# A change to a kernel

A Trainium2 kernel in raw Bass. Each change is traced through the code before it is run; then its result is given, and at the end why.

## The inputs

From the reference program:

~~~python
kernel_name = 'mk_seq_postln_d1_jaxref_r8_235fc1'
_drawn_inputs = setup_inputs
def setup_inputs(seed: int=0):
    np.random.seed(seed)
    _w = jnp.asarray
    def _L0_attn_setup():
        import jax, jax.numpy as jnp
        import numpy as np
        B, N, D, H = (4, 256, 128, 8)
        HD = D // H
        TEMPER = 1.0
        LN_EPS = 1e-05
        def _leaky(x):
            return jnp.where(x > 0, x, 0.01 * x)
        key = jax.random.key(seed)
        ks = jax.random.split(key, 6)
        return {'h': jax.random.normal(ks[0], (B, N, D), dtype=jnp.float32), 'Wl': jax.random.normal(ks[1], (D, D), dtype=jnp.float32) * D ** (-0.5), 'Wr': jax.random.normal(ks[2], (D, D), dtype=jnp.float32) * D ** (-0.5), 'att_l': jax.random.normal(ks[3], (1, HD), dtype=jnp.float32) * HD ** (-0.5), 'att_r': jax.random.normal(ks[4], (1, HD), dtype=jnp.float32) * HD ** (-0.5), 'Wf': jax.random.normal(ks[5], (D, D), dtype=jnp.float32) * D ** (-0.5), 'ln_gamma': jnp.ones((D,), dtype=jnp.float32), 'ln_beta': jnp.zeros((D,), dtype=jnp.float32)}
    _L0_attn_in = _L0_attn_setup()
    def _L0_ffn_setup():
        import jax, jax.numpy as jnp
        import numpy as np
        D_MODEL = 128
        D_HIDDEN = 512
        NUM_BANKS = 16
        NUM_SELECTED = 2
        key = jax.random.key(seed)
        ks = jax.random.split(key, 7)
        s = 0.02
        return {'tensor': jax.random.normal(ks[0], (4, 128, D_MODEL), dtype=jnp.float32), 'Wr': jax.random.normal(ks[1], (D_MODEL, NUM_BANKS), dtype=jnp.float32) * s, 'br': jnp.zeros((NUM_BANKS,), dtype=jnp.float32), 'W1': jax.random.normal(ks[2], (NUM_BANKS, D_MODEL, D_HIDDEN), dtype=jnp.float32) * s, 'b1': jnp.zeros((NUM_BANKS, D_HIDDEN), dtype=jnp.float32), 'W2': jax.random.normal(ks[3], (NUM_BANKS, D_HIDDEN, D_MODEL), dtype=jnp.float32) * s, 'b2': jnp.zeros((NUM_BANKS, D_MODEL), dtype=jnp.float32)}
    _L0_ffn_in = _L0_ffn_setup()
    _d = {'L0_attn_h': _L0_attn_in['h'], 'L0_attn_Wl': _L0_attn_in['Wl'], 'L0_attn_Wr': _L0_attn_in['Wr'], 'L0_attn_att_l': _L0_attn_in['att_l'], 'L0_attn_att_r': _L0_attn_in['att_r'], 'L0_attn_Wf': _L0_attn_in['Wf'], 'L0_attn_ln_gamma': _L0_attn_in['ln_gamma'], 'L0_attn_ln_beta': _L0_attn_in['ln_beta'], 'L0_ffn_Wr': _L0_ffn_in['Wr'], 'L0_ffn_br': _L0_ffn_in['br'], 'L0_ffn_W1': _L0_ffn_in['W1'], 'L0_ffn_b1': _L0_ffn_in['b1'], 'L0_ffn_W2': _L0_ffn_in['W2'], 'L0_ffn_b2': _L0_ffn_in['b2']}
    _x0 = _d['L0_attn_h']
    _d['L0_attn_h'] = jax.random.normal(jax.random.fold_in(jax.random.key(seed), 1), (8, 256, 128), dtype=_x0.dtype)
    del _x0
    return _d
def setup_inputs(seed=0):
    import zlib
    import numpy as np
    out = dict(_drawn_inputs(seed))
    spreads = {'L0_attn_ln_gamma': (1.0, 0.2),
     'L0_attn_ln_beta': (0.0, 0.1),
     'L0_ffn_br': (0.0, 0.619),
     'L0_ffn_b1': (0.0, 0.8),
     'L0_ffn_b2': (0.0, 0.625)}
    factors = {'L0_attn_Wl': 8.0,
     'L0_attn_att_l': 8.0,
     'L0_ffn_Wr': 3.81,
     'L0_ffn_W1': 7.143,
     'L0_ffn_W2': 5.526}
    for name, (base, spread) in spreads.items():
        noise = np.random.default_rng([zlib.crc32(name.encode()), seed]).standard_normal(out[name].shape)
        drawn = base * np.exp(spread * noise) if base else spread * noise
        out[name] = jnp.asarray(drawn.astype(out[name].dtype))
    for name, factor in factors.items():
        out[name] = (out[name] * factor).astype(out[name].dtype)
    return out
~~~

## The kernel

This version passes the check below. Parts that the changes do not touch are left out, as marked.

~~~python
import numpy as np
import concourse.bass as bass
from concourse import mybir
from contextlib import ExitStack
P = 128
B, N, D = 8, 256, 128
H, HD = 8, 16
E, F = 16, 512
TOK = B * N
NT = TOK // P
NCH = 4
TC = NT // NCH
CW = TC * P
FC = F // P
K2 = 2
Q = (TOK * K2 + E * (P - 1)) // P
LN_EPS = 1e-5
REGION = TOK + P
REG_T = REGION // P
XROWS = E * REGION + P
# ... lines 21 to 26 stand in the diff
        out[name] = (at, at + w)
        at += w
    return out, at
PCOLS0, PW0 = columns([("wr_t", D), ("wl_t", D), ("att_r", 1), ("att_l", 1)])
PCOLS, PW = columns([("wf_t", D), ("gamma", D), ("beta", D), ("gate_w", E), ("gate_b", E)])
CCOLS0, CWID0 = columns([("same_head", D), ("head_of", H), ("head_first", H)])
CCOLS, CWID = columns([("ident", P), ("before", P), ("token", NT), ("iota_e", E), ("bank_no", P), ("dump", Q), ("pad_row", 3),
                       ("region", E), ("bank_before", E * E), ("tile_floor", E * E), ("tile", 1), ("start", E),
                       ("minus_half", TC)])
def shape_constants():
# ... lines 37 to 43 left out
    put("head_of", p // HD == np.arange(H)[None])
    put("head_first", p == HD * np.arange(H)[None])
# ... lines 46 to 51 left out
    put("pad_row", np.concatenate([K2 * TOK + p, np.full_like(p, -1), np.ones_like(p)], axis=1))
    put("region", REGION * e[None])
    put("bank_before", (e[None, :] < e[:, None]).reshape(1, -1))
    put("tile_floor", np.broadcast_to(P * e[None, :], (E, E)).reshape(1, -1))
    put("tile", p)
    put("start", REG_T * e[None] + p - E * REG_T)
    put("minus_half", -0.5)
    return c0, c
def routed_block(nc, h, h_t, first_params, params, first_consts, consts, w1, w2, b1, b2, out, x_rows, y_rows):
# ... lines 61 to 64 left out
    with ctx:
        def sb(name, shape, dt=f32):
            return ctx.enter_context(nc.sbuf_tensor(name, shape, dt))
        def sem(name):
            return ctx.enter_context(nc.semaphore(name))
        par0, par, con0, con = sb("par0", [P, PW0]), sb("par", [P, PW]), sb("con0", [P, CWID0]), sb("con", [P, CWID])
        views = {}
        for t, cols in ((par0, PCOLS0), (par, PCOLS), (con0, CCOLS0), (con, CCOLS)):
            for name, (lo, hi) in cols.items():
                views[name] = t[:, lo:hi]
# ... lines 75 to 84 left out
        att_l_blk = sb("att_l_blk", [D, H])
        h_beta = sb("h_beta", [P, NT, D])
        gates = sb("gates", [P, 2, NT, E])
        gates_t = sb("gates_t", [TC * E, NCH, P])
# ... lines 89 to 93 left out
        stat = sb("stat", [D, NCH, 4])
        csum = sb("csum", [D, NCH, 2])
        statd = sb("statd", [D, 2, 4, H])
        csumd = sb("csumd", [D, 2, 2, H])
        stat_tok = sb("stat_tok", [P, 2, 4, H])
        rowmax = sb("rowmax", [P, 32])
        d0 = sb("d0", [P, 32])
        d1 = sb("d1", [P, 32])
        row = sb("row", [P, 32])
        den = sb("den", [P, 32])
        rden = sb("rden", [P, 32])
        scale = sb("scale", [P, 2, TC, H])
        g_sb = sb("g_sb", [H, 2, 2, D])
        scale_t = sb("scale_t", [H, 2, CW])
# ... lines 108 to 113 stand in the diff
        x1t = sb("x1t", [D, 2, CW])
        lg = sb("lg", [P, NT, E])
        top = sb("top", [P, NT, 8])
        topi = sb("topi", [P, NT, 8], u32)
        pick = sb("pick", [P, NT, K2, E])
        both = sb("both", [P, NT, E], bf16)
        exin = sb("exin", [P, NT, E + 1])
        exo = sb("exo", [P, NT, E + 1])
        esum = sb("esum", [P, NT])
        g12 = sb("g12", [P, NT, K2])
        rsel = sb("rsel", [P, TC, K2, E])
        rankf = sb("rankf", [P, 2, TC * K2])
        slot = sb("slot", [P, NT * K2], i32)
        pads_at = sb("pads_at", [1, E], i32)
        pad_rows = sb("pad_rows", [P, W])
        ntl = sb("ntl", [P, E])
        cmp = sb("cmp", [P, E * E])
# ... lines 131 to 150 left out
        base = h_beta
        x1 = x1_rows[:, :, 0:D]
        ya, yb, res = h_sb, ht_sb[:, :].rearrange("p (t d) -> p t d", d=D), h_beta
# ... lines 154 to 156 left out
        ps_lg, ps_rank, ps_count = ps_rt[:, 0:64], ps_rt[:, 128:208], ps_rt[:, 192:208]
        ps_tiles, ps_byq, ps_gt, ps_bias = bk[3], bk[2], bk[1], bk[5:7]
        ps_h, ps_x, ps_y = (bk[0:2], bk[2:4]), (bk[4], bk[7]), bk[5:7]
        par0_in, par_in, con0_in, con_in = sem("par0_in"), sem("par_in"), sem("con0_in"), sem("con_in")
        h_in = [sem(f"h_in{j}") for j in range(NCH)]
        ht_in = [sem(f"ht_in{j}") for j in range(NCH)]
        w_in, b_in, b2_cleared = sem("w_in"), sem("b_in"), sem("b2_cleared")
        ones_ready, blocks_ready, before_ready = sem("ones_ready"), sem("blocks_ready"), sem("before_ready")
        hbeta_ready, tags_ready = sem("hbeta_ready"), sem("tags_ready")
        dve_link, pool_link, parts_link, row_no_link = (
            sem("dve_link"), sem("pool_link"), sem("parts_link"), sem("row_no_link"))
        fr_ready, fl_ready = sem("fr_ready"), sem("fl_ready")
        low_r_ready, pos_l_ready = sem("low_r_ready"), sem("pos_l_ready")
        leaky_r_ready, leaky_l_ready = sem("leaky_r_ready"), sem("leaky_l_ready")
        sr_ready, negmax_ready, col_ready, csumd_ready = (
            sem("sr_ready"), sem("negmax_ready"), sem("col_ready"), sem("csumd_ready"))
        sl_ready, g_ready, g_copied = sem("sl_ready"), sem("g_ready"), sem("g_copied")
        d1_ready, row_ready = sem("d1_ready"), sem("row_ready")
        scale_ready, scale_t_ready, scale_t_copied = sem("scale_ready"), sem("scale_t_ready"), sem("scale_t_copied")
# ... lines 176 to 182 stand in the diff
        exin_ready, exo_ready = sem("exin_ready"), sem("exo_ready")
        slot_ready, dispatched, pads_at_ready, pads_ready, pads_out = (
            sem("slot_ready"), sem("dispatched"), sem("pads_at_ready"), sem("pads_ready"), sem("pads_out"))
        row_bank_ready, tiles_turned, tiles_ready = sem("row_bank_ready"), sem("tiles_turned"), sem("tiles_ready")
        bank_hot_ready, by_q_summed, by_q_ready = sem("bank_hot_ready"), sem("by_q_summed"), sem("by_q_ready")
        gates_ready, gates_turned, gates_t_ready, bias_ready, base_ready = (
            sem("gates_ready"), sem("gates_turned"), sem("gates_t_ready"), sem("bias_ready"), sem("base_ready"))
        x_in = [sem(f"x_in{k}") for k in range(DEPTH)]
        scattered = [sem(f"scattered{k}") for k in range(DEPTH)]
        xt_done, xt_copied, dst_ready = sem("xt_done"), sem("xt_copied"), sem("dst_ready")
        w1_ready, up_low, up_high = sem("w1_ready"), sem("up_low"), sem("up_high")
        relu_dve, relu_act = sem("relu_dve"), sem("relu_act")
        down_done, yo_ready = sem("down_done"), sem("yo_ready")
        y_in = [sem(f"y_in{j}") for j in range(NCH)]
        y1_scaled, y1_added, res_ready, out_done = sem("y1_scaled"), sem("y1_added"), sem("res_ready"), sem("out_done")
# ... lines 198 to 204 left out
        def tiles(j):
            return slice(TC * j, TC * (j + 1))
        def by_tile(a):
            return a[:, :].rearrange("p (t d) -> p t d", t=TC)
        def loop(engine, step):
            full = Q // DEPTH
            for k in range(DEPTH):
                step(k, k, 0)
            with engine.Fori(1, full) as i:
                for k in range(DEPTH):
                    step(DEPTH * i + k, k, i)
            for q in range(DEPTH * full, Q):
# ... lines 217 to 227 stand in the diff
            for j in range(NCH):
                sp.dma_start(ht_sb[:, j * CW:(j + 1) * CW], h_t[:, j * CW:(j + 1) * CW]).then_inc(ht_in[j], 16)
            for j in range(NCH):
                sp.dma_start(by_batch(h_sb, j), h_v[:, 2 * j:2 * j + 2, :]).then_inc(h_in[j], 16)
            for e in range(0, E, 4):
                sp.dma_start(w1_sb[:, e * F:(e + 4) * F], w1[:, e * F:(e + 4) * F]).then_inc(w_in, 16)
                sp.dma_start(w2_sb[:, e * F:(e + 4) * F], w2[:, e * F:(e + 4) * F]).then_inc(w_in, 16)
            sp.dma_start(b1_sb[:, :], b1[:, :]).then_inc(b_in, 16)
# ... lines 236 to 240 left out
            sp.wait_ge(pads_at_ready, 1)
            for e in range(0, E, 2):
                at = sp.value_load(pads_at[0:1, e:e + 1], min_val=e * REGION, max_val=e * REGION + TOK)
                sp.dma_start(x_rows[bass.ds(at, P), :], pad_rows[:, :]).then_inc(pads_out, 16)
            sp.wait_ge(tiles_ready, 1)
            sp.wait_ge(dispatched, 16 * NT * K2)
            sp.wait_ge(pads_out, 16 * (E + 1))
            def fetch(q, k, i):
                at = sp.value_load(tile_row[0:1, bass.ds(q, 1)], min_val=0, max_val=E * REGION)
# ... lines 250 to 252 left out
                sp.dma_start(xg[:, k, :], x_rows[bass.ds(at, P), :]).then_inc(x_in[k], 16)
# ... lines 254 to 256 left out
            for j in range(NCH):
                sp.dma_start(by_batch(ya, j), ya_v[:, 2 * j:2 * j + 2, :]).then_inc(y_in[j], 16)
                sp.dma_start(by_batch(yb, j), yb_v[:, 2 * j:2 * j + 2, :]).then_inc(y_in[j], 16)
            for j in range(NCH):
                sp.wait_ge(res_ready, j + 1)
                sp.dma_start(out_v[:, 2 * j:2 * j + 2, :], by_batch(res, j)).then_inc(out_done, 16)
            sp.wait_ge(out_done, 16 * NCH)
        @block.scalar
        def _(act):
            act.dma_start(con0[:, :], first_consts[:, :]).then_inc(con0_in, 16)
            act.dma_start(con[:, :], consts[:, :]).then_inc(con_in, 16)
            act.dma_start(par[:, :], params[:, :]).then_inc(par_in, 16)
            def project(j):
                s = j % 2
                act.wait_ge(fr_ready, j + 1)
                if j >= 2:
                    act.wait_ge(sr_ready, j - 1)
                nc.scalar.activation(leaky_r[:, s, :], ps_fr[s][:, :], ACT.Copy, scale=0.01).then_inc(low_r_ready, 1)
                act.wait_ge(fl_ready, j + 1)
                if j >= 2:
# ... lines 277 to 283 stand in the diff
                    act.wait_ge(csumd_ready, j - 1)
                for b in range(2):
                    nc.scalar.activation(col[:, s, b * N:(b + 1) * N], ps_sr[:, b * N:(b + 1) * N], ACT.Exp,
                                         bias=stat[:, j, b:b + 1],
                                         accum_out=stat[:, j, 2 + b:3 + b]).then_inc(col_ready, 1)
            def weigh(j):
                s = j % 2
                act.wait_ge(g_ready, j + 1)
                if j >= 2:
# ... lines 293 to 319 stand in the diff
                at = act.value_load(pads_at[0:1, e:e + 1], min_val=e * REGION, max_val=e * REGION + TOK)
                act.dma_start(x_rows[bass.ds(at, P), :], pad_rows[:, :]).then_inc(pads_out, 16)
            held = [act.alloc_register(f"act_bank{k}") for k in range(2)]
            def load_w1(q, k):
                act.reg_load(held[k % 2], bank[0:1, bass.ds(q, 1)])
                e = act.snap(held[k % 2], min_val=0, max_val=E - 1)
                nc.scalar.activation(w1_now[:, k % 2, :], w1_sb[:, bass.ds(e * F, F)], ACT.Copy).then_inc(w1_ready, 1)
# ... lines 327 to 340 left out
                if not known(q) or q + 1 < Q:
                    load_w1(q + 1, k + 1)
                relu_high(q, k)
            loop(act, step)
            for j in range(NCH):
                act.wait_ge(y_in[j], 32)
                for t in range(TC * j, TC * (j + 1)):
# ... lines 348 to 355 stand in the diff
            def link(ins):
                links[0] += 1
                ins.then_inc(pool_link, 1)
                pool.wait_ge(pool_link, links[0])
            nc.gpsimd.memset(ones[:, :], 1.0)
            nc.gpsimd.memset(ones_bf[:, :], 1.0).then_inc(ones_ready, 1)
            nc.gpsimd.memset(b2_sb[:, :, :], 0.0).then_inc(b2_cleared, 1)
            nc.gpsimd.memset(pad_rows[:, 0:D], 0.0)
            nc.gpsimd.memset(x1_rows[:, :, D + 2:D + 3], 0.0)
            pool.wait_ge(con_in, 16)
            nc.gpsimd.tensor_copy(pad_rows[:, D:W], views["pad_row"]).then_inc(pads_ready, 1)
# ... lines 367 to 376 stand in the diff
                pool.wait_ge(pos_l_ready, j + 1)
                nc.gpsimd.tensor_tensor(leaky_l[:, s, :], leaky_l[:, s, :], neg_l[:, s, :],
                                        ALU.subtract).then_inc(leaky_l_ready, 1)
                if j == 0:
                    pool.wait_ge(par_in, 16)
                    pool.wait_ge(con_in, 16)
                pool.wait_ge(h_in[j], 16)
                nc.gpsimd.tensor_tensor(h_beta[:, tiles(j), :], h_sb[:, tiles(j), :],
                                        views["beta"].unsqueeze(1).to_broadcast([P, TC, D]),
                                        ALU.add).then_inc(hbeta_ready, 1)
# ... lines 387 to 402 stand in the diff
                    for c in range(K2):
# ... lines 404 to 410 stand in the diff
                                             yo[:, q % DEPTH, :], None).then_inc(scattered[q % DEPTH], 16)
            for j in range(NCH):
                pool.wait_ge(y1_scaled, j + 1)
                pool.wait_ge(base_ready, j + 1)
                nc.gpsimd.tensor_tensor(ya[:, tiles(j), :], ya[:, tiles(j), :], base[:, tiles(j), :],
                                        ALU.add).then_inc(y1_added, 1)
                if j:
                    rsqrt(2, j - 1)
            rsqrt(2, NCH - 1)
        @block.vector
        def _(dve):
            links = [0]
            def link(ins):
                links[0] += 1
                ins.then_inc(dve_link, 1)
                dve.wait_ge(dve_link, links[0])
            dve.wait_ge(par0_in, 16)
            dve.wait_ge(con0_in, 16)
            nc.vector.tensor_scalar(att_r_blk[:, :], views["same_head"], views["att_r"], None, ALU.mult)
            nc.vector.tensor_scalar(att_l_blk[:, :], views["head_of"], views["att_l"], None,
                                    ALU.mult).then_inc(blocks_ready, 1)
            def project(j):
                s = j % 2
                dve.wait_ge(low_r_ready, j + 1)
                nc.vector.tensor_tensor(leaky_r[:, s, :], ps_fr[s][:, :], leaky_r[:, s, :],
                                        ALU.max).then_inc(leaky_r_ready, 1)
# ... lines 437 to 447 stand in the diff
                                                         ps_fr[s][:, b * N:(b + 1) * N], ALU.mult, ALU.mult,
                                                         accum_out=csum[:, j, b:b + 1])
                link(ins)
                if j >= 2:
                    dve.wait_ge(g_ready, j - 1)
                nc.vector.tensor_tensor(csumd[:, s, :, :], views["head_of"].unsqueeze(1).to_broadcast([D, 2, H]),
                                        csum[:, j, :].unsqueeze(2).to_broadcast([D, 2, H]), ALU.mult)
# ... lines 455 to 472 stand in the diff
                nc.vector.tensor_tensor(scale[:, s, :, :].rearrange("p t h -> p (t h)"), row[:, :], rden[:, :],
                                        ALU.mult).then_inc(scale_ready, 1)
            def moments(n, x, j):
                for t in range(TC):
                    ins = nc.vector.bn_stats(bst[:, t, :], x[:, TC * j + t, :])
# ... lines 478 to 484 stand in the diff
                nc.vector.tensor_tensor(x1[:, tiles(j), :], by_tile(ps_mix), h_sb[:, tiles(j), :],
# ... lines 486 to 498 stand in the diff
                for t in range(TC * j, TC * (j + 1)):
                    ins = nc.vector.max(top[:, t, :], lg[:, t, :])
                link(ins)
                for t in range(TC * j, TC * (j + 1)):
                    ins = nc.vector.max_index(topi[:, t, :], top[:, t, :], lg[:, t, :])
                link(ins)
                link(nc.vector.tensor_tensor(
                    pick[:, T, :, :], views["iota_e"].unsqueeze(1).unsqueeze(1).to_broadcast([P, TC, K2, E]),
                    topi[:, T, 0:K2].unsqueeze(3).to_broadcast([P, TC, K2, E]), ALU.is_equal))
                nc.vector.tensor_tensor(both[:, T, :], pick[:, T, 0, :], pick[:, T, 1, :],
                                        ALU.add).then_inc(both_ready, 1)
                nc.vector.tensor_tensor(exin[:, T, 0:E], lg[:, T, :], top[:, T, 0:1].to_broadcast([P, TC, E]),
                                        ALU.subtract)
# ... lines 512 to 543 stand in the diff
            link(nc.vector.tensor_reduce(off[:, :], by_bank(cmp), AX, ALU.add))
            nc.vector.tensor_scalar(start[:, :], off[:, :], -1.0, None, ALU.mult)
            link(nc.vector.tensor_tensor(endt[:, :], off[:, :], ntl[:, :], ALU.add))
            nc.vector.tensor_tensor(start[:, :], start[:, :], views["start"], ALU.add)
            link(nc.vector.tensor_scalar(past[:, :], endt[:, :], views["tile"], None, ALU.is_le))
            link(nc.vector.scalar_tensor_tensor(within[:, :], off[:, :], views["tile"], past[:, :], ALU.is_le,
                                                ALU.subtract))
            nc.vector.scalar_tensor_tensor(junk_e[:, 0, :], start[:, :], 1.0, within[:, :], ALU.mult, ALU.mult,
                                           accum_out=row_bank[:, 0:1])
            nc.vector.scalar_tensor_tensor(junk_e[:, 1, :], views["iota_e"], 1.0, within[:, :], ALU.mult, ALU.mult,
                                           accum_out=row_bank[:, 1:2]).then_inc(row_bank_ready, 1)
            dve.wait_ge(tiles_turned, 1)
            nc.vector.tensor_scalar(tile_row[:, :], ps_tiles[0:1, 0:Q], float(E * REG_T), float(P), ALU.add, ALU.mult)
# ... lines 557 to 561 left out
            link(nc.vector.tensor_tensor(gates[:, 0, :, :], pick[:, :, 0, :],
                                         g12[:, :, 0:1].to_broadcast([P, NT, E]), ALU.mult))
            link(nc.vector.tensor_tensor(gates[:, 1, :, :], pick[:, :, 1, :],
                                         g12[:, :, 1:2].to_broadcast([P, NT, E]), ALU.mult))
            nc.vector.tensor_tensor(gates[:, 0, :, :], gates[:, 0, :, :], gates[:, 1, :, :],
                                    ALU.add).then_inc(gates_ready, 1)
# ... lines 568 to 570 left out
            for j in range(NCH):
                dve.wait_ge(bias_ready, j + 1)
                nc.vector.tensor_tensor(base[:, tiles(j), :], by_tile(ps_bias[j % 2]), x1[:, tiles(j), :],
                                        ALU.add).then_inc(base_ready, 1)
# ... lines 575 to 577 left out
            def relu_low(q, k, c):
                if c == 0:
                    dve.wait_ge(up_low, q + 1)
                nc.vector.tensor_scalar(hid[:, k % 2, c, :], ps_h[k % 2][0][:, c * P:(c + 1) * P],
                                        by_q[:, c, bass.ds(q, 1)], 0.0, ALU.add, ALU.max).then_inc(relu_dve, 1)
# ... lines 583 to 587 left out
            def index_parts(q, k, n=2):
# ... lines 589 to 592 left out
                nc.vector.tensor_tensor(dump[:, 0:n], tag[:, :, D + 2], views["dump"][:, bass.ds(q, n)],
                                        ALU.mult).then_inc(parts_link, n)
            def index_rows(q, k, n=2):
                dve.wait_ge(parts_link, q + n)
                nc.vector.scalar_tensor_tensor(row_no[:, 0:n], first[:, 0:n], float(TOK), xg[:, k:k + n, D],
                                               ALU.mult, ALU.add).then_inc(row_no_link, n)
            def index(q, k, n=2):
                dve.wait_ge(row_no_link, q + n)
                nc.vector.tensor_tensor(dst[:, bass.ds(q, n)], row_no[:, 0:n], dump[:, 0:n],
                                        ALU.add).then_inc(dst_ready, n)
# ... lines 603 to 623 left out
            for j in range(NCH):
                dve.wait_ge(y_in[j], 32)
                dve.wait_ge(y1_added, j + 1)
                for t in range(TC * j, TC * (j + 1)):
                    ins = nc.vector.scalar_tensor_tensor(ya[:, t, :], yb[:, t, :], g12[:, t, 1:2], ya[:, t, :],
                                                         ALU.mult, ALU.add)
                link(ins)
                moments(2, ya, j)
        @block.tensor
        def _(pe):
            ident = views["ident"]
            def project(j):
                s = j % 2
                if j == 0:
                    pe.wait_ge(par0_in, 16)
                pe.wait_ge(ht_in[j], 16)
                rows = ht_sb[:, j * CW:(j + 1) * CW]
                if j >= 2:
                    pe.wait_ge(csumd_ready, j - 1)
                nc.tensor.matmul(ps_fr[s][:, :], views["wr_t"], rows, start=True, stop=True).then_inc(fr_ready, 1)
# ... lines 644 to 650 stand in the diff
                    pe.wait_ge(col_ready, 2 * j)
                pe.wait_ge(leaky_r_ready, j + 1)
                nc.tensor.matmul(ps_sr[:, :], att_r_blk[:, :], leaky_r[:, j % 2, :], start=True,
                                 stop=True).then_inc(sr_ready, 1)
            def weigh(j):
                s = j % 2
                if j == 0:
                    pe.wait_ge(ones_ready, 1)
                    pe.wait_ge(par_in, 16)
# ... lines 660 to 662 left out
                pe.wait_ge(leaky_l_ready, j + 1)
                for t in range(TC):
                    nc.tensor.matmul(ps_sl[:, H * t:H * (t + 1)], leaky_l[:, s, t * P:(t + 1) * P],
                                     att_l_blk[:, :], start=True, stop=True)
                pe.wait_ge(csumd_ready, j + 1)
                nc.tensor.matmul(ps_stat, ones[:, :], statd[:, s, :, :].rearrange("p k h -> p (k h)"), start=True,
                                 stop=True).then_inc(sl_ready, 1)
                for b in range(2):
# ... lines 671 to 677 stand in the diff
                else:
                    pe.wait_ge(y_ready, j)
                pe.wait_ge(scale_ready, j + 1)
# ... lines 681 to 704 stand in the diff
                for t in range(TC * (j + 1)):
                    lo = max(t - TC * j + 1, 0)
                    nc.tensor.matmul(ps_rank[:, E * lo:E * (TC + 1)], ones_bf[:, :],
                                     both[:, t, :].unsqueeze(1).to_broadcast([P, TC + 1 - lo, E]),
                                     start=t == 0, stop=False, skip_group_check=True)
                for t in range(TC):
# ... lines 711 to 717 stand in the diff
                                       start=True, stop=True)
            ins = nc.tensor.transpose(ps_tiles[0:E, 2 * Q:2 * Q + P], within[:, :], ident)
            ins.then_inc(tiles_turned, 1)
            pe.wait_ge(b_in, 16 * (1 + TC))
            pe.wait_ge(bank_hot_ready, 1)
            for c in range(FC + 1):
                which = b1_sb[:, c * P:(c + 1) * P] if c < FC else views["bank_no"][0:E, :]
                ins = nc.tensor.matmul(ps_byq[:, c * Q:(c + 1) * Q], which, bank_hot[:, :], start=True, stop=True)
            ins.then_inc(by_q_summed, 1)
            pe.wait_ge(gates_ready, 1)
            for j in range(NCH):
                ins = nc.tensor.transpose(ps_gt[0:TC * E, j * P:(j + 1) * P],
                                          gates[:, 0, tiles(j), :].rearrange("p t e -> p (t e)"), ident)
            ins.then_inc(gates_turned, 1)
            pe.wait_ge(gates_t_ready, 1)
            for j in range(NCH):
# ... lines 734 to 773 left out
def kernel(L0_attn_h, L0_attn_Wl, L0_attn_Wr, L0_attn_att_l, L0_attn_att_r, L0_attn_Wf, L0_attn_ln_gamma,
# ... lines 775 to 780 left out
    h, wl, wr, att_l, att_r, wf, gamma, beta, gw, gb, w1, b1, w2, b2 = a
# ... lines 782 to 784 left out
    ins = {
        "h": h,
        "h_t": h.reshape(B, P, 2, D).transpose(3, 0, 2, 1).reshape(D, TOK),
        "first_params": np.concatenate([wr.T, wl.T, np.tile(att_r.reshape(-1), H)[:, None],
                                        np.tile(att_l.reshape(-1), H)[:, None]], axis=1),
        "params": np.concatenate([wf.T, rows(gamma), rows(beta), gw, rows(gb)], axis=1),
# ... lines 791 to 797 left out
    ins = {k: np.ascontiguousarray(v) for k, v in ins.items()}
# ... lines 799 to 806 left out
~~~

## The check

Each version is built for the chip and then run in the instruction-level simulator with its race detector on. The run must end, and the outputs must be finite and agree with the reference within bounds. A version can fail by a data race, a semaphore race, a deadlock, NaN or inf, wrong values, a read of memory that it has not written, or a refusal by the build. The simulator fills memory that was never written with NaN and refuses most reads of bytes that still belong to an earlier tile.

## Change 1, to the kernel above

~~~diff
--- before.py
+++ after.py
@@ -21,6 +21,10 @@
 W = D + 3
 DEPTH = 4
 YROWS = K2 * TOK + Q * P
+STAGES = (("project", 0), ("scores", 3.5), ("factors", 5), ("weigh", 7), ("scales", 9), ("turn", 10.5), ("mix", 12),
+          ("norm1", 16), ("norm2", 20), ("turn_x1", 22), ("logits", 24), ("rank", 28), ("dispatch", 30))
+SPACING = 11
+ORDER = [(j, name) for _, j, name in sorted((SPACING * j + at, j, name) for name, at in STAGES for j in range(NCH))]
 def columns(widths):
     at, out = 0, {}
     for name, w in widths:
@@ -108,6 +112,7 @@
         bst = sb("bst", [P, TC, 6])
         mv = sb("mv", [P, 3, NCH, TC, 2])
         ve = sb("ve", [P, 3, NCH, TC])
+        negmean = sb("negmean", [P, 3, NCH, TC])
         rstd = sb("rstd", [P, 3, NCH, TC])
         shift = sb("shift", [P, 3, NCH, TC])
         x1_rows = sb("x1_rows", [P, NT, W])
@@ -176,7 +181,7 @@
         fh_ready, y_ready = sem("fh_ready"), sem("y_ready")
         mv_ready = [sem(f"mv_ready{n}") for n in range(3)]
         rstd_ready = [sem(f"rstd_ready{n}") for n in range(3)]
-        yn_ready, z_ready, x1_ready = sem("yn_ready"), sem("z_ready"), sem("x1_ready")
+        x1_low, x1_high = sem("x1_low"), sem("x1_high")
         x1t_ready, x1t_copied = sem("x1t_ready"), sem("x1t_copied")
         lg_ready, both_ready, rank_ready, rank_read = (
             sem("lg_ready"), sem("both_ready"), sem("rank_ready"), sem("rank_read"))
@@ -217,11 +222,10 @@
                 step(q, q % DEPTH, full)
         def known(q):
             return isinstance(q, int)
-        def wave(stages):
-            for r in range(NCH + len(stages) - 1):
-                for k in reversed(range(len(stages))):
-                    if stages[k] is not None and 0 <= r - k < NCH:
-                        stages[k](r - k)
+        def in_order(**parts):
+            for j, name in ORDER:
+                if name in parts:
+                    parts[name](j)
         @block.sync
         def _(sp):
             sp.dma_start(par0[:, :], first_params[:, :]).then_inc(par0_in, 16)
@@ -277,7 +281,7 @@
                     act.wait_ge(sl_ready, j - 1)
                 nc.scalar.activation(neg_l[:, s, :], ps_fl[:, :], ACT.Relu, scale=-0.01)
                 nc.scalar.activation(leaky_l[:, s, :], ps_fl[:, :], ACT.Relu).then_inc(pos_l_ready, 1)
-            def attend(j):
+            def factors(j):
                 s = j % 2
                 act.wait_ge(negmax_ready, j + 1)
                 if j >= 2:
@@ -293,27 +297,28 @@
                     act.wait_ge(fh_ready, j - 1)
                 nc.scalar.activation(g_sb[:, s, :, :].rearrange("h b d -> h (b d)"), ps_g[0:H, 0:2 * D],
                                      ACT.Copy).then_inc(g_copied, 1)
+            def scales(j):
                 act.wait_ge(d1_ready, j + 1)
                 nc.scalar.activation(row[:, :], d1[:, :], ACT.Exp).then_inc(row_ready, 1)
-            def mix(j):
+            def turn(j):
                 act.wait_ge(scale_t_ready, j + 1)
                 nc.scalar.activation(scale_t[:, j % 2, :], ps_mix[0:H, :], ACT.Copy).then_inc(scale_t_copied, 1)
-            def normalise(n, dst_, x, j, done):
+            def normalise(n, dst_, x, j, which, done):
                 act.wait_ge(rstd_ready[n], j + 1)
-                for t in range(TC):
+                for t in which:
                     ins = nc.scalar.activation(dst_[:, TC * j + t, :], x[:, TC * j + t, :], ACT.Identity,
                                                scale=rstd[:, n, j, t:t + 1], bias=shift[:, n, j, t:t + 1])
                 ins.then_inc(done, 1)
-            def norm1(j):
-                normalise(0, x1, x1, j, yn_ready)
             def norm2(j):
-                normalise(1, x1, x1, j, x1_ready)
-            def logits(j):
+                normalise(1, x1, x1, j, range(TC // 2, TC), x1_high)
+            def turn_x1(j):
                 act.wait_ge(x1t_ready, j + 1)
                 nc.scalar.activation(x1t[:, j % 2, :], ps_rt[:, :], ACT.Copy).then_inc(x1t_copied, 1)
+            def rank(j):
                 act.wait_ge(exin_ready, j + 1)
                 nc.scalar.activation(exo[:, tiles(j), :], exin[:, tiles(j), :], ACT.Exp).then_inc(exo_ready, 1)
-            wave([project, attend, weigh, mix, norm1, norm2, logits, None])
+            in_order(project=project, factors=factors, weigh=weigh, scales=scales, turn=turn, norm2=norm2,
+                     turn_x1=turn_x1, rank=rank)
             act.wait_ge(pads_ready, 1)
             act.wait_ge(pads_at_ready, 1)
             for e in range(1, E, 2):
@@ -348,8 +353,8 @@
                     ins = nc.scalar.activation(ya[:, t, :], ya[:, t, :], ACT.Copy, scale=g12[:, t, 0:1])
                 ins.then_inc(y1_scaled, 1)
                 if j:
-                    normalise(2, res, ya, j - 1, res_ready)
-            normalise(2, res, ya, NCH - 1, res_ready)
+                    normalise(2, res, ya, j - 1, range(TC), res_ready)
+            normalise(2, res, ya, NCH - 1, range(TC), res_ready)
         @block.gpsimd
         def _(pool):
             links = [0]
@@ -367,10 +372,12 @@
             nc.gpsimd.tensor_copy(x1_rows[:, :, D:D + 1], views["token"].unsqueeze(2)).then_inc(tags_ready, 1)
             def rsqrt(n, j):
                 pool.wait_ge(mv_ready[n], j + 1)
-                nc.gpsimd.tensor_scalar(shift[:, n, j, :], mv[:, n, j, :, 0], -1.0, None, ALU.mult)
-                link(nc.gpsimd.tensor_scalar(ve[:, n, j, :], mv[:, n, j, :, 1], LN_EPS, None, ALU.add))
+                if n == 0:
+                    nc.gpsimd.tensor_tensor(rstd[:, n, j, :], ve[:, n, j, :], views["minus_half"],
+                                            ALU.pow).then_inc(rstd_ready[n], 1)
+                    return
                 link(nc.gpsimd.tensor_tensor(rstd[:, n, j, :], ve[:, n, j, :], views["minus_half"], ALU.pow))
-                nc.gpsimd.tensor_tensor(shift[:, n, j, :], shift[:, n, j, :], rstd[:, n, j, :],
+                nc.gpsimd.tensor_tensor(shift[:, n, j, :], negmean[:, n, j, :], rstd[:, n, j, :],
                                         ALU.mult).then_inc(rstd_ready[n], 1)
             def project(j):
                 s = j % 2
@@ -387,16 +394,10 @@
             def mix(j):
                 rsqrt(0, j)
             def norm1(j):
-                pool.wait_ge(yn_ready, j + 1)
-                link(nc.gpsimd.tensor_tensor(x1[:, tiles(j), :], x1[:, tiles(j), :],
-                                             views["gamma"].unsqueeze(1).to_broadcast([P, TC, D]), ALU.mult))
-                pool.wait_ge(hbeta_ready, j + 1)
-                nc.gpsimd.tensor_tensor(x1[:, tiles(j), :], x1[:, tiles(j), :], h_beta[:, tiles(j), :],
-                                        ALU.add).then_inc(z_ready, 1)
-            def norm2(j):
                 rsqrt(1, j)
             def dispatch(j):
-                pool.wait_ge(x1_ready, j + 1)
+                pool.wait_ge(x1_low, j + 1)
+                pool.wait_ge(x1_high, j + 1)
                 pool.wait_ge(tags_ready, 1)
                 pool.wait_ge(slot_ready, j + 1)
                 for t in range(TC * j, TC * (j + 1)):
@@ -404,7 +405,7 @@
                         nc.gpsimd.indirect_dma_start(
                             x_rows[:, :], bass.IndirectOffsetOnAxis(ap=slot[:, K2 * t + c:K2 * t + c + 1], axis=0),
                             x1_rows[:, t, :], None).then_inc(dispatched, 16)
-            wave([project, None, None, mix, norm1, norm2, None, dispatch])
+            in_order(project=project, mix=mix, norm1=norm1, dispatch=dispatch)
             for q in range(Q):
                 pool.wait_ge(yo_ready, q + 1)
                 nc.gpsimd.indirect_dma_start(y_rows[:, :], bass.IndirectOffsetOnAxis(ap=dst[:, q:q + 1], axis=0),
@@ -437,11 +438,12 @@
                 if j == 0:
                     dve.wait_ge(con_in, 16)
                     nc.vector.tensor_copy(before_bf[:, :], views["before"]).then_inc(before_ready, 1)
-            def attend(j):
-                s = j % 2
+            def scores(j):
                 dve.wait_ge(sr_ready, j + 1)
                 nc.vector.tensor_reduce(stat[:, j, 0:2], ps_sr[:, :].rearrange("p (b n) -> p b n", b=2), AX,
                                         ALU.max, negate=True).then_inc(negmax_ready, 1)
+            def factors(j):
+                s = j % 2
                 for b in range(2):
                     dve.wait_ge(col_ready, 2 * j + b + 1)
                     ins = nc.vector.scalar_tensor_tensor(junk[:, b, :], col[:, s, b * N:(b + 1) * N], 1.0,
@@ -455,18 +457,21 @@
                 nc.vector.tensor_tensor(statd[:, s, :, :], views["head_first"].unsqueeze(1).to_broadcast([D, 4, H]),
                                         stat[:, j, :].unsqueeze(2).to_broadcast([D, 4, H]),
                                         ALU.mult).then_inc(csumd_ready, 1)
+            def by_bank(a):
+                return a[:, :].rearrange("p (e k) -> p e k", e=E)
+            def quad(a):
+                return a.rearrange("p (b u h) -> p b u h", b=2, u=2)
             def weigh(j):
                 s = j % 2
                 dve.wait_ge(sl_ready, j + 1)
                 link(nc.vector.tensor_copy(stat_tok[:, s, :, :].rearrange("p k h -> p (k h)"), ps_stat))
-                def per_tile(a):
-                    return a.unsqueeze(2).to_broadcast([P, 2, 2, H])
-                def quad(a):
-                    return a.rearrange("p (b u h) -> p b u h", b=2, u=2)
-                negr, tot = per_tile(stat_tok[:, s, 0:2, :]), per_tile(stat_tok[:, s, 2:4, :])
+                negr = stat_tok[:, s, 0:2, :].unsqueeze(2).to_broadcast([P, 2, 2, H])
                 link(nc.vector.tensor_tensor(quad(rowmax[:, :]), quad(ps_sl), negr, ALU.subtract))
                 link(nc.vector.tensor_tensor(d0[:, :], ps_sl, rowmax[:, :], ALU.subtract))
                 nc.vector.tensor_tensor(quad(d1[:, :]), quad(d0[:, :]), negr, ALU.subtract).then_inc(d1_ready, 1)
+            def scales(j):
+                s = j % 2
+                tot = stat_tok[:, s, 2:4, :].unsqueeze(2).to_broadcast([P, 2, 2, H])
                 dve.wait_ge(row_ready, j + 1)
                 link(nc.vector.tensor_tensor(quad(den[:, :]), quad(row[:, :]), tot, ALU.mult))
                 link(nc.vector.reciprocal(rden[:, :], den[:, :]))
@@ -478,7 +483,11 @@
                 link(ins)
                 for t in range(TC):
                     ins = nc.vector.bn_aggr(mv[:, n, j, t, :], bst[:, t, :])
-                ins.then_inc(mv_ready[n], 1)
+                link(ins)
+                if n:
+                    nc.vector.tensor_scalar(negmean[:, n, j, :], mv[:, n, j, :, 0], -1.0, None, ALU.mult)
+                nc.vector.tensor_scalar(ve[:, n, j, :], mv[:, n, j, :, 1], LN_EPS, None,
+                                        ALU.add).then_inc(mv_ready[n], 1)
             def mix(j):
                 dve.wait_ge(h_in[j], 16)
                 dve.wait_ge(fh_ready, j + 1)
@@ -486,13 +495,28 @@
                                         ALU.add).then_inc(y_ready, 1)
                 dve.wait_ge(y_ready, j + 1)
                 moments(0, x1, j)
+                if j == 0:
+                    dve.wait_ge(par_in, 16)
+                for t in range(TC):
+                    nc.vector.scalar_tensor_tensor(x1[:, TC * j + t, :], x1[:, TC * j + t, :], mv[:, 0, j, t, 0:1],
+                                                   views["gamma"], ALU.subtract, ALU.mult)
+            def norm1(j):
+                dve.wait_ge(hbeta_ready, j + 1)
+                dve.wait_ge(rstd_ready[0], j + 1)
+                for t in range(TC):
+                    ins = nc.vector.scalar_tensor_tensor(x1[:, TC * j + t, :], x1[:, TC * j + t, :],
+                                                         rstd[:, 0, j, t:t + 1], h_beta[:, TC * j + t, :],
+                                                         ALU.mult, ALU.add)
+                link(ins)
+                moments(1, x1, j)
             def norm2(j):
-                dve.wait_ge(z_ready, j + 1)
-                moments(1, x1, j)
+                dve.wait_ge(rstd_ready[1], j + 1)
+                for t in range(TC // 2):
+                    ins = nc.vector.tensor_scalar(x1[:, TC * j + t, :], x1[:, TC * j + t, :], mv[:, 1, j, t, 0:1],
+                                                  rstd[:, 1, j, t:t + 1], ALU.subtract, ALU.mult)
+                ins.then_inc(x1_low, 1)
             def logits(j):
                 T = tiles(j)
-                if j == 0:
-                    dve.wait_ge(par_in, 16)
                 dve.wait_ge(lg_ready, j + 1)
                 link(nc.vector.tensor_tensor(lg[:, T, :], ps_lg.rearrange("p (t e) -> p t e", t=TC),
                                              views["gate_b"].unsqueeze(1).to_broadcast([P, TC, E]), ALU.add))
@@ -512,32 +536,31 @@
                 nc.vector.tensor_tensor(exin[:, T, E:E + 1], top[:, T, 1:2], top[:, T, 0:1],
                                         ALU.subtract).then_inc(exin_ready, 1)
                 nc.vector.tensor_copy(x1_rows[:, T, D + 1:D + 2], topi[:, T, 0:1])
+            def rank(j):
+                T = tiles(j)
+                T2 = slice(TC * K2 * j, TC * K2 * (j + 1))
                 dve.wait_ge(rank_ready, j + 1)
                 nc.vector.tensor_tensor(
                     rsel[:, :, :, :], pick[:, T, :, :],
                     ps_rank[:, 0:TC * E].rearrange("p (t e) -> p t e", t=TC).unsqueeze(2)
                     .to_broadcast([P, TC, K2, E]), ALU.mult).then_inc(rank_read, 1)
-                if j == NCH - 1:
-                    nc.vector.tensor_tensor(pads_at[:, :], ps_count[0:1, :], views["region"][0:1, :],
-                                            ALU.add).then_inc(pads_at_ready, 1)
-                    link(nc.vector.tensor_tensor(by_bank(cmp), by_bank(views["tile_floor"]),
-                                                 ps_count.unsqueeze(2).to_broadcast([P, E, E]), ALU.is_lt))
-            def by_bank(a):
-                return a[:, :].rearrange("p (e k) -> p e k", e=E)
-            def place(j):
-                T = tiles(j)
-                T2 = slice(TC * K2 * j, TC * K2 * (j + 1))
                 dve.wait_ge(rank_read, j + 1)
                 ranks = rankf[:, j % 2, :]
                 link(nc.vector.tensor_reduce(ranks, rsel[:, :, :, :].rearrange("p t k e -> p (t k) e"), AX, ALU.add))
                 nc.vector.scalar_tensor_tensor(slot[:, T2].rearrange("p (t k) -> p t k", k=K2), topi[:, T, 0:K2],
                                                float(REGION), ranks.rearrange("p (t k) -> p t k", k=K2),
                                                ALU.mult, ALU.add).then_inc(slot_ready, 1)
+                if j == NCH - 1:
+                    nc.vector.tensor_tensor(pads_at[:, :], ps_count[0:1, :], views["region"][0:1, :],
+                                            ALU.add).then_inc(pads_at_ready, 1)
+                    link(nc.vector.tensor_tensor(by_bank(cmp), by_bank(views["tile_floor"]),
+                                                 ps_count.unsqueeze(2).to_broadcast([P, E, E]), ALU.is_lt))
                 dve.wait_ge(exo_ready, j + 1)
                 link(nc.vector.tensor_reduce(esum[:, T], exo[:, T, 0:E], AX, ALU.add))
                 link(nc.vector.reciprocal(g12[:, T, 0], esum[:, T]))
                 link(nc.vector.tensor_tensor(g12[:, T, 1], exo[:, T, E], g12[:, T, 0], ALU.mult))
-            wave([project, attend, weigh, mix, None, norm2, logits, place])
+            in_order(project=project, scores=scores, factors=factors, weigh=weigh, scales=scales, mix=mix, norm1=norm1,
+                     norm2=norm2, logits=logits, rank=rank)
             link(nc.vector.tensor_reduce(ntl[:, :], by_bank(cmp), AX, ALU.add))
             link(nc.vector.tensor_tensor(by_bank(cmp), by_bank(views["bank_before"]),
                                          ntl[:, :].unsqueeze(1).to_broadcast([P, E, E]), ALU.mult))
@@ -644,7 +667,7 @@
                 if j:
                     pe.wait_ge(pos_l_ready, j)
                 nc.tensor.matmul(ps_fl[:, :], views["wl_t"], rows, start=True, stop=True).then_inc(fl_ready, 1)
-            def attend(j):
+            def scores(j):
                 if j == 0:
                     pe.wait_ge(blocks_ready, 1)
                 else:
@@ -671,7 +694,7 @@
                     ins = nc.tensor.matmul(ps_g[0:H, b * D:(b + 1) * D], csumd[:, s, b, :], views["wf_t"],
                                            start=True, stop=True)
                 ins.then_inc(g_ready, 1)
-            def mix(j):
+            def turn(j):
                 s = j % 2
                 if j == 0:
                     pe.wait_ge(con_in, 16)
@@ -681,24 +704,29 @@
                 for t in range(TC):
                     ins = nc.tensor.transpose(ps_mix[0:H, t * P:(t + 1) * P], scale[:, s, t, :], ident)
                 ins.then_inc(scale_t_ready, 1)
+            def mix(j):
+                s = j % 2
                 pe.wait_ge(g_copied, j + 1)
                 pe.wait_ge(scale_t_copied, j + 1)
                 for t in range(TC):
                     ins = nc.tensor.matmul(ps_mix[:, t * P:(t + 1) * P], scale_t[:, s, t * P:(t + 1) * P],
                                            g_sb[:, s, t // 2, :], start=True, stop=True)
                 ins.then_inc(fh_ready, 1)
-            def logits(j):
+            def turn_x1(j):
                 if j:
                     pe.wait_ge(rank_read, j)
-                pe.wait_ge(x1_ready, j + 1)
+                pe.wait_ge(x1_low, j + 1)
+                pe.wait_ge(x1_high, j + 1)
                 for t in range(TC):
                     ins = nc.tensor.transpose(ps_rt[:, t * P:(t + 1) * P], x1[:, TC * j + t, :], ident)
                 ins.then_inc(x1t_ready, 1)
+            def logits(j):
                 pe.wait_ge(x1t_copied, j + 1)
                 for t in range(TC):
                     ins = nc.tensor.matmul(ps_lg[:, E * t:E * (t + 1)], x1t[:, j % 2, t * P:(t + 1) * P],
                                            views["gate_w"], start=True, stop=True)
                 ins.then_inc(lg_ready, 1)
+            def rank(j):
                 if j == 0:
                     pe.wait_ge(before_ready, 1)
                 pe.wait_ge(both_ready, j + 1)
@@ -711,7 +739,8 @@
                     ins = nc.tensor.matmul(ps_rank[:, E * t:E * (t + 1)], before_bf[:, :], both[:, TC * j + t, :],
                                            start=False, stop=t == TC - 1, skip_group_check=True)
                 ins.then_inc(rank_ready, 1)
-            wave([project, attend, weigh, mix, None, None, logits, None])
+            in_order(project=project, scores=scores, weigh=weigh, turn=turn, mix=mix, turn_x1=turn_x1, logits=logits,
+                     rank=rank)
             pe.wait_ge(row_bank_ready, 1)
             for c in range(2):
                 ins = nc.tensor.matmul(ps_tiles[0:1, c * Q:(c + 1) * Q], row_bank[:, c:c + 1], ident[:, 0:Q],
~~~

### Trace

1. The hunks, in the diff's order.
   - Constants `STAGES`, `SPACING = 11`, `ORDER`: one global order of (time, j, name).
   - `negmean` [P,3,NCH,TC]: a small SBUF buffer.
   - Semaphores: `yn_ready, z_ready, x1_ready` become `x1_low, x1_high`.
   - `wave` becomes `in_order`.
   - ACT: `attend` becomes `factors` and `mix` becomes `turn`; `scales`, `turn_x1`, `rank` are split off. ACT loses `norm1`; its `norm2` covers tiles 2 and 3.
   - Pool: `rsqrt(0)` yields only `rstd`; the gamma and `h_beta` work on x1 goes.
   - DVE: `attend` and `weigh` are split; `moments` writes `ve` and `negmean`; `mix` gains an x1 multiply; `norm1` is new; `norm2` does tiles 0 and 1; `rank` absorbs `place`.
   - PE: stages are split; `turn_x1` waits on both x1 semaphores.

2. Could the new order deadlock? Times are 11j + at. On PE, `turn(1)` at 21.5 waits `y_ready` 1 from `mix(0)` at 12. `turn_x1(1)` at 33 waits `rank_read` 1 from `rank(0)` at 28. `project(2)` at 22 waits `csumd_ready` 1 from `factors(0)` at 5. `scores(1)` at 14.5 waits `col_ready` 2 from ACT `factors(0)`. On DVE, `scales(0)` at 9 waits `row_ready` from ACT `scales(0)`, which needs `d1_ready` from `weigh(0)` at 7. For j=3, `rank` at 61 waits on PE and ACT `rank` at 61, which need `logits` at 57. Every printed wait points at an earlier or equal time, where the producing half precedes; no cycle appears.

3. Semaphore counts: `x1_low` gets one increment per j on DVE, `x1_high` one per j on ACT, and readers wait j+1 on both. `mv_ready[n]` and `rstd_ready[n]` keep one per j. `if n == 0 ... return` still increments `rstd_ready[0]` once. No wait can be met by a foreign increment.

4. `negmean` and `ve`: DVE writes both, then `ve` carries `.then_inc(mv_ready[n], 1)`; Pool waits that before reading. The `bn_aggr` group has `link(ins)` ahead of both readers. `negmean` is used only for n of 1 or 2, and written `if n:`. `shift` for n = 0 is neither written nor read. `minus_half` is guarded by Pool's earlier `pool.wait_ge(con_in, 16)`. All have writers.

5. Operands: `scalar_tensor_tensor` takes x1, `mv[:, 0, j, t, 0:1]` and `views["gamma"]`, all SBUF f32 starting at partition 0, so the quadrant rule on two SBUF inputs does not bite. `par_in` is awaited at j = 0 before gamma is read. Legal.

6. PSUM reuse: `turn_x1(j)` overwrites `ps_rt` after `rank_read` j, while `lg` was read and linked before `both_ready`. `pads_at` and `cmp` read `ps_count` only at j = 3, with no later `turn_x1`. `ps_mix` is protected by `y_ready` and `scale_t_copied`. Lines 660-662 are left out. Nothing printed conflicts.

7. Single buffers `row`, `d1`, `rowmax`: `weigh(1)` is at 18, `scales(0)` at 9, and `link` stands between on DVE. ACT rewrites `row` only after `d1_ready` 2, later on DVE than the read of the first. `stat_tok` has two slots. `scale` slot 0 is rewritten at 31, after DVE saw `fh_ready` 1, which follows `turn(0)`. These close.

8. x1 split between engines: `norm2` on DVE takes tiles 4j and 4j+1, ACT 4j+2 and 4j+3. ACT's input comes through `rstd_ready[1]`, which follows `mv_ready[1]`, which follows the linked x1 writes and `bn_stats` of `norm1`. Disjoint and ordered.

9. Now DVE's `mix` into DVE's `norm1`. `mix` ends with four in-place writes `x1[:, TC * j + t, :] ... ALU.subtract, ALU.mult`; none has a `then_inc` or a `link`. `norm1` reads the same x1 after `dve.wait_ge(hbeta_ready, j + 1)` and `dve.wait_ge(rstd_ready[0], j + 1)`. Does `rstd_ready[0]` cover the writes? Pool raises it after `mv_ready[0]`, which is on `ve`, issued before the four writes. `hbeta_ready` is Pool's own `h_beta` sum. Neither follows the writes.

10. Do instructions between them carry a wait that covers? For j = 1, `mix(1)` is at 23, `logits(0)` at 24, `norm1(1)` at 27; `logits` holds several `link` calls, and each waits on a later DVE completion, so the writes are covered. For j = 2 and 3, `logits(1)` at 35 and `logits(2)` at 46 do the same. For j = 0, `mix(0)` is at 12 and there is no `logits(-1)`. The only DVE stage before `norm1(0)` at 16 is `scores(1)` at 14.5; `factors(1)` also has time 16, but the tie sorts by j, so it comes after.

11. What does `scores(1)` contribute? It waits `sr_ready` 2, which needs PE `scores(1)`, fed by `leaky_r_ready` 2 from DVE `project(1)` at 11, and by `col_ready` 2. Both precede `mix(0)`'s last four writes. Its reduce increments `negmax_ready`, which ACT waits on, not DVE. So at j = 0 tiles 0 to 3 of x1 are written by one DVE instruction and read and rewritten by another with no semaphore between.

12. Does queue order excuse it? The Trainium skill's VectorE page says the per-instruction drain does not make a same-engine read-after-write safe. It also says one intervening DVE op was measured to remove the stale read, and here at least one stands between. That is a measured silicon effect, not a semaphore ordering. The kernel itself puts a link on comparable pairs, such as `norm1` into `moments`.

13. Weighing: arithmetic, counts and the order hold. One pair stays unordered on every schedule: x1 at j = 0, `mix` to `norm1` on VectorE. A detector that goes by completion semaphores should report it before any value is compared; the remaining doubt is whether it credits the engine's own order across the intervening reduce. The forecast is a data race.

Verdict before the run: it fails with a data race (chance of passing: 24 in 100).

### Result

The version failed with a data race.

~~~text
RaceCondition: Single-core race (core 0)
READ(x1_rows) without proper synchronization with prior op WRITE(x1_rows) which is DVE instruction #28, but this READ is only synchronized with DVE instructions through #27.
Prior Instruction I-1339 : DVE TensorScalarPtr wait:S[par_in]>=16 out=[dt.float32@x1_rows_set:[[2096, 128], [1, 128]]] in=[dt.float32@x1_rows_set:[[2096, 128], [1, 128]], dt.float32@mv_set:[[96, 128], [1, 1]], dt.float32@par_set+128:[[416, 128], [1, 128]]] op0=AluOpType.subtract reverse0=False op1=AluOpType.mult reverse1=False apply_transpose=False is_tensor_scalar_addr=False is_scalar_tensor_tensor=True is_tensor_tensor_scan=False negate_second_output=False 
Current Instruction I-1347 : DVE TensorScalarPtr wait:S[rstd_ready0]>=1 out=[dt.float32@x1_rows_set:[[2096, 128], [1, 128]]] in=[dt.float32@x1_rows_set:[[2096, 128], [1, 128]], dt.float32@rstd_set:[[48, 128], [1, 1]], dt.float32@h_beta_set:[[2048, 128], [1, 128]]] op0=AluOpType.mult reverse0=False op1=AluOpType.add reverse1=False apply_transpose=False is_tensor_scalar_addr=False is_scalar_tensor_tensor=True is_tensor_tensor_scan=False negate_second_output=False 
~~~

## Trying a fix

Step 9 found this fault. I-1339 is the tile 0 gamma write of `mix(0)`, DVE instruction #28, and I-1347 is the tile 0 read of `norm1(0)`, synchronized only through #27. The four writes need a completion wait before that read; a `link` after the loop supplies it.

~~~diff
--- before.py
+++ after.py
@@ -499,6 +499,8 @@
                     dve.wait_ge(par_in, 16)
                 for t in range(TC):
-                    nc.vector.scalar_tensor_tensor(x1[:, TC * j + t, :], x1[:, TC * j + t, :], mv[:, 0, j, t, 0:1],
-                                                   views["gamma"], ALU.subtract, ALU.mult)
+                    ins = nc.vector.scalar_tensor_tensor(x1[:, TC * j + t, :], x1[:, TC * j + t, :],
+                                                         mv[:, 0, j, t, 0:1], views["gamma"],
+                                                         ALU.subtract, ALU.mult)
+                link(ins)
             def norm1(j):
                 dve.wait_ge(hbeta_ready, j + 1)
~~~

The link increments `dve_link` on the fourth gamma write and waits for it on VectorE, so all four writes finish before `norm1` reads them. It uses the running link count and waits only on an earlier instruction of the same engine, so it adds no deadlock. The other printed x1 hand-overs already carry a link or a semaphore. The remaining risk is a second fault in the reordered stages, above all at the PSUM waits in left-out lines. Chance of passing: 86 in 100.

The patched version passed the check.

The run confirms that the `link` after the fourth gamma write ends the race and that no second fault shows; the patched version was not run on a chip. The patch cures the fault and keeps the whole change. It waits earlier than it must: VectorE waits already at the end of `mix`, before `scores(1)` or `logits`, although only `norm1` needs the writes. For j = 1 to 3 the links in `logits` already covered them.

## Why change 1 failed

The rule is the one in the message: a read must be synchronized with the write before it, on the same engine too. The Trainium skill's VectorE page agrees that the drain does not make a same-engine read-after-write safe.

Before the change, ScalarE normalised `x1` and raised `yn_ready`, and Pool put a `link` between its two passes.

Whether a chip is harmed is unclear: that page measured stale reads between consecutive ops, and one intervening op removed them. Here three more writes and the reduce of `scores(1)` lie between the first pair.

The trace in hindsight. The forecast was right, by the real cause. Step 9 decided it, and steps 10 and 11 placed it at j = 0, which the message's `rstd_ready0` >= 1 confirms.

Step 8 holds as well: the chain through `rstd_ready[1]` and `mv_ready[1]` does cover the linked writes of `norm1`.

The result settles step 13's doubt: the checker does not credit DVE's own order across the intervening reduce. Step 6 noted left-out lines; the verdict did not rest on them, and the patched version passed without a change there.

To carry over. When work moves from another engine onto VectorE and becomes two in-place passes over one buffer, check that the second pass comes after an explicit drain or a wait on a semaphore raised by the first pass's last write or by a later VectorE compute instruction, not just by an instruction issued before it; do so at the first trip, where no other stage's links stand between.
